# A change to a kernel

A Trainium2 kernel in Tile for eight cores. Each change is traced through the code before it is run; then its result is given, and at the end why.

## The inputs

From the reference program:

~~~python
kernel_name = 'mk_seq_preln_d1_jaxref_r8_710799'
~~~

The reference program's inputs, by name, type and shape, before any split over the cores:

~~~text
L0_attn_hidden_states: bfloat16 [8, 256, 128]
L0_attn_Wq: bfloat16 [128, 128]
L0_attn_Wk: bfloat16 [128, 128]
L0_attn_Wv: bfloat16 [128, 128]
L0_attn_Wb: bfloat16 [4, 128]
L0_attn_qconv_w: bfloat16 [128, 4]
L0_attn_kconv_w: bfloat16 [128, 4]
L0_attn_vconv_w: bfloat16 [128, 4]
L0_attn_fir_short_w: bfloat16 [4, 32, 3]
L0_attn_fir_long_w: bfloat16 [4, 32, 63]
L0_attn_gate_w1: bfloat16 [256, 160]
L0_attn_gate_b1: bfloat16 [256]
L0_attn_gate_w2: bfloat16 [16, 256]
L0_attn_log_temp: bfloat16 [4]
L0_attn_base_bias: bfloat16 [4, 4]
L0_attn_floor_raw: bfloat16 [4, 4]
L0_attn_onorm_w: bfloat16 [32]
L0_attn_Wo: bfloat16 [128, 128]
L0_ffn_Wg: bfloat16 [128, 8]
L0_ffn_W11: bfloat16 [8, 128, 256]
L0_ffn_W12: bfloat16 [8, 128, 256]
L0_ffn_W2: bfloat16 [8, 256, 128]
~~~

## The kernel

This version passes the check below. Parts that the changes do not touch are left out, as marked.

~~~python
import numpy as np
import ml_dtypes
import concourse.bass as bass
import concourse.tile as tile
from concourse import mybir
from concourse.libnrt import PhysicalAddress, get_dma_mask_from_physical, logical_to_physical_core_id
BF = mybir.dt.bfloat16
F32 = mybir.dt.float32
ALU = mybir.AluOpType
AF = mybir.ActivationFunctionType
AX = mybir.AxisListType
EPS_LN = 1e-5
def input_shard_spec():
    return {"L0_attn_hidden_states": (("core_a", "core_b", "hbm"), None, None)}
def _consts():
    p = np.arange(128)[:, None]
    f = np.arange(128)[None, :]
    same = (p // 32) == (f // 32)
    cols = {}
    parts = []
    off = 0
    def add(name, a):
        nonlocal off
        full = np.zeros((128, a.shape[1]), np.float32)
        full[: a.shape[0]] = a
        cols[name] = (off, a.shape[0], a.shape[1])
        parts.append(full)
        off += a.shape[1]
    hs = ((p // 32) == np.arange(4)[None, :]).astype(np.float32)
    i32 = np.arange(32)[None, :]
    add("ident", (p == f).astype(np.float32))
    add("hsel", hs)
    add("negL", -(i32 < (p % 32)).astype(np.float32))
    add("r32", (i32 == (p % 32)).astype(np.float32))
    add("bd", same.astype(np.float32))
    add("maskP", ((p % 32) <= i32).astype(np.float32))
    add("negI", -(p == f).astype(np.float32))
    add("cent", (p == f) - same / 32.0)
    add("hsel32", hs / 32.0)
    add("cen128", (p == f) - np.full((128, 128), 1 / 128.0))
    add("avg", np.full((128, 128), 1 / 128.0))
    for pi in (3, 1, 0):
        for s in range(2):
            m = np.zeros((128, 32), np.float32)
            for h in range(4):
                m[h * 32:(h + 1) * 32, 8 * pi + 2 * h + s] = 1 / 32.0
            add(f"sel{pi}{s}", m)
    add("rep32", (np.arange(32)[:, None] == (f % 32)).astype(np.float32))
    add("ones", np.ones((1, 128), np.float32))
    return np.concatenate(parts, 1), cols
WARM = 6
SEQ = (
# ... lines 53 to 55 left out
HOW = "vpvvvpva"
def kernel(tc, ins, outs):
# ... lines 58 to 61 left out
    CW = carr.shape[1]
    CA = 196
    V, S, P, T = nc.vector, nc.scalar, nc.gpsimd, nc.tensor
    LNEXP = "natural_log_exp_and_others"
    with tc.sbuf_pool(name="sb", bufs=1) as sb:
        ob = sb.tile([128, 2, 128], BF, name="ob")
        every = sb.tile([128, 7, 256], BF, name="every")
# ... lines 69 to 89 left out
def _body(tc, nc, g, ctab, ccols, CW, CA, V, S, P, T, LNEXP, sb, ob):
    with tc.psum_pool(name="ps", bufs=1) as pp:
        def ps(shape, dt=F32):
            return pp.tile(shape, dt, name="ps", tag="ps", bufs=8)
        late = _attn(tc, nc, g, ctab, ccols, CW, CA, V, S, P, T, LNEXP, sb, ps)
        _tail(tc, nc, g, ctab, ccols, CW, CA, V, S, P, T, LNEXP, sb, ps, ob, late)
def _attn(tc, nc, g, ctab, ccols, CW, CA, V, S, P, T, LNEXP, sb, ps):
    def st(shape, dt, name, **k):
        return sb.tile(shape, dt, name=name, **k)
    def mm(out, lhsT, rhs, start=True, stop=True):
        T.matmul(out, lhsT, rhs, start=start, stop=stop, skip_group_check=True)
    xt = st([128, 2, 128], BF, "xt")
    ct = st([128, CW], BF, "ct")
    W3 = st([128, 3, 128], BF, "W3")
    cw = st([128, 3, 4], BF, "cw")
    wb = st([4, 128], BF, "wb")
    fw = st([128, 68], BF, "fw")
    P.memset(fw[:, 0:65:64], 0.0)
    gw1 = st([128, 2, 160], BF, "gw1")
    gw2 = st([16, 256], BF, "gw2")
    b1b = st([128, 2], BF, "b1b")
    row = st([1, 36], BF, "row")
    selp = st([128, 6, 128], BF, "selp")
    P.memset(selp[:, :, 32:128], 0.0)
    onw = st([32, 1], BF, "onw")
    wo = st([128, 128], BF, "wo")
    xp = st([128, 2, 128], BF, "xp")
    wg = st([128, 8], BF, "wg")
    w11 = st([128, 8, 256], BF, "w11")
    w12 = st([128, 8, 256], BF, "w12")
    w2 = st([128, 8, 2, 128], BF, "w2")
    S.dma_start(cw[:, 0, :], g["a_kconv_w"][:, :])
    S.dma_start(row[:, 0:4], g["a_log_temp"].unsqueeze(0))
    D = nc.sync.dma_start
    D(xt[:], g["a_hidden_states"][0].rearrange("(t p) d -> p t d", p=128))
# ... lines 125 to 128 left out
    D(wb[:], g["a_Wb"][:, :])
    D(cw[:, 2, :], g["a_qconv_w"][:, :])
    D(W3[:, 2, :], g["a_Wq"][:, :])
    D(fw[:, 1:64], g["a_fir_long_w"].rearrange("h d k -> (h d) k"))
    D(fw[:, 65:68], g["a_fir_short_w"].rearrange("h d k -> (h d) k"))
    D(ct[:, CA:CW], ctab[:, CA:CW])
    so = ccols["sel30"][0]
    D(selp[:, :, 0:32], ctab[:, so:so + 192].rearrange("p (a b) -> p a b", a=6))
    D(row[:, 4:20], g["a_floor_raw"].rearrange("h p -> (h p)").unsqueeze(0))
    D(row[:, 20:36], g["a_base_bias"].rearrange("h p -> (h p)").unsqueeze(0))
    D(gw1[:], g["a_gate_w1"].rearrange("(a p) c -> p a c", p=128))
    D(gw2[:], g["a_gate_w2"][:, :])
    D(b1b[:], g["a_gate_b1"].rearrange("(a p) -> p a", p=128))
    D(onw[:], g["a_onorm_w"].unsqueeze(1))
    D(wo[:], g["a_Wo"][:, :])
    D(xp[:], g["a_hidden_states"][0].rearrange("(p t) d -> p t d", t=2))
    D(wg[:], g["f_Wg"][:, :])
    D(w11[:], g["f_W11"].rearrange("e h i -> h e i"))
    D(w12[:], g["f_W12"].rearrange("e h i -> h e i"))
    D(w2[:], g["f_W2"].rearrange("e (a p) h -> p e a h", p=128))
    def C(name):
        o, rows, w = ccols[name]
        return ct[0:rows, o:o + w]
    ident = C("ident")
    warm = st([128, 512], BF, "warm")
    V.memset(warm[:], 0.0)
# ... lines 155 to 157 left out
    P.memset(epsc[:, 0:1], EPS_LN)
    P.memset(epsc[:, 1:2], 1e-6)
    xnT = st([128, 3 + 256], BF, "xnT")
    PB = st([128, 4, 318], BF, "PB")
    vpad = PB[:, 3, :]
    vT = PB[:, 3, 62:318]
    P.memset(xnT[:, 0:3], 0.0)
    P.memset(PB[:, 3, 0:62], 0.0)
    km = st([128, 8, 128], BF, "km")
    PTx = st([128, 4, 2, 128], BF, "PTx")
    V.memset(km[:], 0.0)
    V.memset(PTx[:], 0.0)
    S.preload_act_table_set(LNEXP)
    wps = ps([128, 512])
    for i in range(WARM):
# ... lines 173 to 182 left out
    S.activation(rs[:], mv[:, :, 1], AF.Ln, bias=epsc[:, 0:1])
    V.scalar_tensor_tensor(ga[:, 0:4], row[:, 0:4], -1.0, row[:, 0:4], ALU.mult, ALU.max)
    S.activation(rs[:], rs[:], AF.Exp, scale=-0.5)
    S.activation(ga[:, 0:4], ga[:, 0:4], AF.Exp, scale=-1.0)
    xn = st([128, 2, 128], BF, "xn")
    for t in range(2):
        V.tensor_scalar(xn[:, t, :], xt[:, t, :], mv[:, t, 0:1], rs[:, t:t + 1], ALU.subtract, ALU.mult)
    dgs, wps3 = [], []
    def wtap_mm(j):
        wp = ps([128, 4, 128])
        mm(wp[:], W3[:, j, :], dgs[j][:])
        wps3.append(wp)
    def diag(j):
        dg = st([128, 4, 128], BF, f"dg{j}")
        P.affine_select(dg[:], cw[:, j, :].unsqueeze(2).to_broadcast([128, 4, 128]),
                        [[0, 4], [1, 128]], ALU.is_equal, 0.0, base=0, channel_multiplier=-1)
        dgs.append(dg)
    M17 = st([128, 32, 17], BF, "M17")
    diag(0)
    diag(1)
    diag(2)
    P.tensor_copy(M17[:], C("r32").unsqueeze(2).to_broadcast([128, 32, 17]))
    w1s = st([128, 256], BF, "w1s")
    P.memset(w1s[:], 0.0)
    nh = st([128, 8], F32, "nh")
    P.memset(nh[:], -0.5)
    Vs = st([128, 4, 316], BF, "Vs")
    P.memset(Vs[:, :, 0:60], 0.0)
    FW = st([128, 4, 17], BF, "FW")
    Wd = st([128, 4, 32, 17], BF, "Wd")
    wt = [st([128, 4, 128], BF, f"wt{j}") for j in range(3)]
    def warmers(n, N=512):
        wps = ps([128, 512])
        for _ in range(n):
            mm(wps[:, 0:N], warm[:, 0:128], warm[:, 0:N])
    wtap_mm(0)
    warmers(1)
    S.copy(wt[0][:], wps3[0][:])
    S.activation(ga[:, 0:4], ga[:, 0:4], AF.Ln, bias=1.0)
    S.preload_act_table_set("silu_and_others")
    tp = ps([128, 2, 128], BF)
    for t in range(2):
        T.transpose(tp[:, t, :], xn[:, t, :], ident)
    V.tensor_copy(xnT[:, 3:259], tp[:].rearrange("p t d -> p (t d)"))
    V.scalar_tensor_tensor(gr[:, 0:4], row[:, 0:4], 0.0, ga[:, 0:4], ALU.max, ALU.add)
    V.tensor_scalar(gr[:, 0:4], gr[:, 0:4], 1e-4, None, ALU.add)
    V.reciprocal(gr[:, 0:4], gr[:, 0:4])
    wbp = ps([128, 4], BF)
    wbT = st([128, 4], BF, "wbT")
    flp = []
    def fwt():
        FWp = ps([128, 4, 17])
        for s in range(4):
            for h in range(4):
                mm(FWp[32 * s:32 * s + 32, h, :], ident[:, 32 * h:32 * h + 32], fw[:, s:s + 65:4], start=(h == 0))
        S.copy(FW[:], FWp[:])
    def fwd(h, E):
        E.tensor_tensor(Wd[:, h], FW[:, h, :].unsqueeze(1).to_broadcast([128, 32, 17]), M17[:], ALU.mult)
    def vsh(x):
        vp = ps([128, 2, 256])
        for hh in range(2):
            h = 2 * x + hh
            for s in range(4):
                mm(vp[32 * s:32 * s + 32, hh, :], ident[:, 32 * h:32 * h + 32], vpad[:, 59 + s:315 + s], start=(hh == 0))
        vsp.append(vp)
    def vsh_ev(x):
        S.copy(Vs[:, 2 * x:2 * x + 2, 60:316], vsp[x][:])
    vsp = []
    firq = list(range(17))
    def fill(n):
        if not flp:
            flp.append(ps([128, 2, 256]))
        fl = flp[0]
        for _ in range(n):
            if not firq:
                return
            m = firq.pop(0)
            for h in range(4):
                hs = slice(32 * h, 32 * h + 32)
                if m < 16:
                    mm(fl[hs, 1, :], Wd[:, h, :, m], Vs[:, h, 4 * m:4 * m + 256], start=(m == 0))
                else:
                    mm(fl[hs, 0, :], Wd[:, h, :, m], Vs[:, h, 60:316], start=False)
    kT = st([128, 256], BF, "kT")
    qT = st([128, 256], BF, "qT")
    cps = []
    def conv(j):
        cp = ps([128, 256])
        for t in range(4):
            mm(cp[:], wt[j][:, t, :], xnT[:, t:t + 256], start=(t == 0), stop=(t == 3))
        cps.append(cp)
    conv(0)
    S.activation(kT[:], cps[0][:], AF.Silu)
    T.transpose(wbp[:], wb[:], ident[0:4, 0:4])
    V.tensor_copy(wbT[:], wbp[:])
    wtap_mm(1)
    S.copy(wt[1][:], wps3[1][:])
    wtap_mm(2)
    small = ps([128, 2, 2, 4])
    for t in range(2):
        mm(small[:, 0, t, :], xnT[:, 3 + 128 * t:131 + 128 * t], wbT[:], start=(t == 0))
    k2 = st([128, 256], BF, "k2")
    V.tensor_mul(k2[:], kT[:], kT[:])
    beta = st([128, 8], F32, "beta")
    S.activation(beta[:], small[:, 0].rearrange("p a b -> p (a b)"), AF.Tanh, scale=0.5)
    S.copy(wt[2][:], wps3[2][:])
    def gram(rhs):
        G = [ps([128, 2, 32]) for _ in range(4)]
        for t in range(2):
            for c in range(4):
                for h in range(4):
                    hs, cs = slice(32 * h, 32 * h + 32), slice(128 * t + 32 * c, 128 * t + 32 * c + 32)
                    mm(G[h][32 * c:32 * c + 32, t, :], kT[hs, cs], rhs[hs, cs])
        return G
    GQ = gram(kT)
    skp = ps([128, 2, 4])
    for t in range(2):
        mm(skp[:, t, :], k2[:, 128 * t:128 * t + 128], C("hsel"))
    ktp = ps([128, 2, 128], BF)
    for t in range(2):
        T.transpose(ktp[:, t, :], kT[:, 128 * t:128 * t + 128], ident)
    conv(1)
    S.activation(vT, cps[1][:], AF.Silu)
    A1 = st([128, 4, 2, 32], F32, "A1")
    nL = C("negL").unsqueeze(1).to_broadcast([128, 2, 32])
    V.tensor_tensor(A1[:, 0], GQ[0][:], nL, ALU.mult)
    V.tensor_tensor(A1[:, 1], GQ[1][:], nL, ALU.mult)
    ske = st([128, 8], F32, "ske")
    V.tensor_scalar(ske[:], skp[:].rearrange("p a b -> p (a b)"), 1e-6, None, ALU.add)
    rk = st([128, 8], F32, "rk")
    P.tensor_tensor(rk[:], ske[:], nh[:], ALU.pow)
    V.tensor_tensor(A1[:, 2], GQ[2][:], nL, ALU.mult)
    dd = st([128, 8], F32, "dd")
    V.reciprocal(dd[:], ske[:])
    V.tensor_tensor(A1[:, 3], GQ[3][:], nL, ALU.mult)
    V.tensor_scalar(beta[:], beta[:], 1.0, 0.5, ALU.add, ALU.mult)
    V.tensor_mul(dd[:], dd[:], beta[:])
    fwt()
    conv(2)
    S.activation(qT[:], cps[2][:], AF.Silu)
    S.activation(gr[:, 4:20], row[:, 4:20], AF.Tanh, scale=0.5)
    vtp = ps([128, 2, 128], BF)
    for t in range(2):
        T.transpose(vtp[:, t, :], vT[:, 128 * t:128 * t + 128], ident)
    X = st([128, 4, 2, 96], BF, "X", tag="X", bufs=2)
    AT = st([128, 4, 2, 32], BF, "AT", tag="AT", bufs=2)
    ddb = dd[:].rearrange("p (t h) -> p h t", t=2).unsqueeze(3).to_broadcast([128, 4, 2, 32])
    rkb = rk[:].rearrange("p (t h) -> p h t", t=2).unsqueeze(3).to_broadcast([128, 4, 2, 32])
    V.tensor_tensor(X[:, :, :, 0:32], A1[:], ddb, ALU.mult)
    V.transpose(AT[:], X[:, :, :, 0:32])
    V.tensor_tensor(X[:, :, :, 64:96], ktp[:].rearrange("p t (h d) -> p h t d", h=4), ddb, ALU.mult)
    kt = st([128, 2, 128], BF, "kt")
    q2 = st([128, 256], BF, "q2")
    P.tensor_scalar(gr[:, 4:20], gr[:, 4:20], 1.0, 0.025, ALU.add, ALU.mult)
    V.tensor_mul(rk[:], rk[:], beta[:])
    V.tensor_copy(kt[:], ktp[:])
    V.tensor_tensor(X[:, :, :, 32:64], vtp[:].rearrange("p t (h d) -> p h t d", h=4), rkb, ALU.mult)
    V.tensor_mul(q2[:], qT[:], qT[:])
    fwd(0, P)
    fwd(1, P)
    W = _gate_weights(tc, C, S, V, P, T, mm, ps, st, ident, gw1, gw2, b1b, row, onw, wo, xt, one1, gr, w1s, wg)
    W["mm"](0)
    PQ = gram(qT)
    PT = st([128, 4, 2, 32], BF, "PT")
    for h in range(4):
        S.copy(PT[:, h], PQ[h][:])
    P.tensor_tensor(PT[:].rearrange("p h t d -> p (h t) d"), PT[:].rearrange("p h t d -> p (h t) d"),
                    C("maskP").unsqueeze(1).to_broadcast([128, 8, 32]), ALU.mult)
    for c in range(4):
        q = slice(32 * c, 32 * c + 32)
        P.tensor_copy(PTx[q, :, :, q], PT[q])
    W["ev"](0)
    fwd(2, V)
    rq = st([128, 256], F32, "rq")
    sqe = st([128, 8], F32, "sqe")
    rqh = st([128, 2, 8], BF, "rqh")
    P4 = st([128, 2, 128, 4], BF, "P4")
    prods = st([128, 4, 4, 256], BF, "prods")
    paths = [PB[:, i, 62:318] for i in range(4)]
    mps = []
    for it in range(5):
        lo = 0 if it < 4 else 32
        SQ = []
        for x in range(2):
            sqt = ps([128, 2, 2, 96])
            hs = slice(2 * x, 2 * x + 2)
            for c in range(4):
                q = slice(32 * c, 32 * c + 32)
                mm(sqt[q, :, :, 32:96], ident[q, q], X[q, hs, :, 32:96], start=True, stop=False)
            for hh in range(2):
                for t in range(2):
                    for c in range(4):
                        q = slice(32 * c, 32 * c + 32)
                        mm(sqt[q, hh, t, lo:96], AT[q, 2 * x + hh, t, :], X[q, 2 * x + hh, t, lo:96], start=False)
            SQ.append(sqt)
            if x == 1 and it < 2:
                vsh(it)
            if x == 0 and it in (2, 4):
                fill(3)
            elif x == 0 and it == 3:
                for i in range(2):
                    mps.append(ps([128, 4, 128]))
                    mm(mps[i][:], ident, C("negI").unsqueeze(1).to_broadcast([128, 4, 128]), start=True, stop=False)
        Xn = st([128, 4, 2, 96], BF, "X", tag="X", bufs=2)
        if it < 4:
            ATn = st([128, 4, 2, 32], BF, "AT", tag="AT", bufs=2)
            S.copy(Xn[:, 0:2, :, 0:32], SQ[0][:, :, :, 0:32])
            S.copy(Xn[:, 0:2, :, 32:96], SQ[0][:, :, :, 32:96])
            V.transpose(ATn[:, 0:2], Xn[:, 0:2, :, 0:32])
            V.tensor_copy(Xn[:, 2:4, :, 0:32], SQ[1][:, :, :, 0:32])
            V.transpose(ATn[:, 2:4], Xn[:, 2:4, :, 0:32])
            if it < 2:
                vsh_ev(it)
            elif it == 2:
                W["ev"](1)
            S.copy(Xn[:, 2:4, :, 32:96], SQ[1][:, :, :, 32:96])
            q = slice(32 * it, 32 * it + 32)
            V.tensor_copy(km[q, it:8:4, :], kt[q, :, :])
            if it == 1:
                fwd(3, V)
            AT = ATn
        else:
            V.tensor_copy(Xn[:, 0:2, :, 32:96], SQ[0][:, :, :, 32:96])
            S.copy(Xn[:, 2:4, :, 32:96], SQ[1][:, :, :, 32:96])
            fill(5)
            S.copy(P4[:, :, :, 3], vtp[:])
        X = Xn
        if it == 0:
            sq = ps([128, 2, 4])
            for t in range(2):
                mm(sq[:, t, :], q2[:, 128 * t:128 * t + 128], C("hsel"))
            V.tensor_scalar(sqe[:], sq[:].rearrange("p a b -> p (a b)"), 1e-6, None, ALU.add)
            P.tensor_tensor(sqe[:], sqe[:], nh[:], ALU.pow)
            P.tensor_copy(rqh[:, 0, :], sqe[:])
            P.tensor_tensor(rqh[:, 1, :], sqe[:], rqh[:, 0, :], ALU.subtract)
            W["norms"]()
            W["rep"]()
        elif it == 1:
            W["mm"](1)
            P.tensor_mul(prods[:, 3, 3, :], paths[3], paths[3])
    MT = st([128, 8, 128], BF, "MT")
    Bp = ps([128, 8, 32])
    def U(h, t):
        return X[:, h, t, 32:64]
    def Wk(h, t):
        return X[:, h, t, 64:96]
    def bmm(c):
        for h in range(4):
            mm(Bp[32 * h:32 * h + 32, c, :], km[:, c, 32 * h:32 * h + 32], U(h, c // 4), start=(c == 0), stop=False)
    bmm(0)
    for t in range(2):
        for h in range(4):
            mm(mps[t][32 * h:32 * h + 32, :, 32 * h:32 * h + 32], Wk(h, t), km[:, 4 * t:4 * t + 4, 32 * h:32 * h + 32], start=False, stop=True)
        for c in range(max(1, 4 * t), min(4 * t + 4, 7)):
            bmm(c)
    fill(3)
    rqp = ps([128, 256])
    Sc = st([128, 8, 32], BF, "Sc")
    V.tensor_copy(Sc[:, 1, :], Bp[:, 0, :])
    S.mul(MT[:, 1, :], mps[0][:, 1, :], -1.0)
    S.mul(MT[:, 2:4, :], mps[0][:, 2:4, :], -1.0)
    S.mul(MT[:, 4:7, :], mps[1][:, 0:3, :], -1.0)
    SBD = st([128, 8, 128], BF, "SBD")
    Qn = st([128, 256], BF, "Qn")
    def sbd(c):
        V.tensor_tensor(SBD[:, c, :].rearrange("p (h d) -> p h d", h=4), Sc[:, c, :].unsqueeze(1).to_broadcast([128, 4, 32]),
                        C("bd").rearrange("p (h d) -> p h d", h=4), ALU.mult)
    def intra(O, part):
        for t in range(2):
            for h in range(4):
                mm(O[32 * h:32 * h + 32, 128 * t:128 * t + 128], (U, Wk)[part](h, t), PTx[:, h, t, :], start=(t == 0), stop=False)
    def squared(src):
        cpx = ps([128, 256])
        mm(cpx[:], C("cent"), src)
        s2 = st([128, 256], BF, "s2", tag="s2", bufs=4)
        S.activation(s2[:], cpx[:], AF.Square)
        return s2
    def p4(i):
        pt_ = ps([128, 2, 128], BF)
        for t in range(2):
            T.transpose(pt_[:, t, :], paths[i][:, 128 * t:128 * t + 128], ident)
        return pt_
    def step(c):
        mm(Bp[:, c, :], MT[:, c, :], Sc[:, c, :], start=False, stop=True)
    def evac(c):
        V.tensor_copy(Sc[:, c + 1, :], Bp[:, c, :])
        if c < 6:
            sbd(c + 1)
    step(1)
    sbd(1)
    for t in range(2):
        for a in range(2):
            for h in range(4):
                mm(rqp[32 * h:32 * h + 32, 128 * t:128 * t + 128], rqh[:, a, 4 * t + h:4 * t + h + 1].to_broadcast([128, 32]), ident, start=(t == 0 and a == 0))
    S.copy(rq[:], rqp[:])
    W["ev"](2)
    S.preload_act_table_set("gelu_and_others")
    W["router"]()
    evac(1)
    step(2)
    Qp = ps([128, 256])
    intra(Qp, 1)
    fill(2)
    W["mm"](2)
    W["ev"](3)
    evac(2)
    step(3)
    fill(17)
    S.copy(PB[:, 0:2, 62:318], flp[0][:])
    evac(3)
    V.tensor_tensor(Qn[:], qT[:], Qp[:], ALU.subtract)
    step(4)
    op = ps([128, 256])
    intra(op, 0)
    s2s = {3: squared(paths[3])}
    evac(4)
    step(5)
    s2s[1] = squared(paths[1])
    s2s[0] = squared(paths[0])
    hps = [ps([128, 256]) for _ in range(2)]
    for a in range(2):
        mm(hps[a][:], W["w1x"][:, 128 * a:128 * a + 128], xnT[:, 3:259], start=True, stop=False)
    evac(5)
    step(6)
    for c in range(1, 7):
        mm(op[:, 32 * c:32 * c + 32], SBD[:, c, :], Qn[:, 32 * c:32 * c + 32], start=False)
    stp = ps([128, 256])
    for n, pi in enumerate((3, 1, 0)):
        mm(stp[:], selp[:, 2 * n, :], paths[pi], start=(n == 0), stop=False)
    evac(6)
    for h in range(4):
        hs = slice(32 * h, 32 * h + 32)
        mm(op[hs, 224:256], Sc[hs, 7, :], Qn[hs, 224:256], start=False)
    dT = paths[2]
    V.tensor_tensor(dT, op[:], rq[:], ALU.mult)
    for n, pi in enumerate((3, 1, 0)):
        mm(stp[:], selp[:, 2 * n + 1, :], s2s[pi][:], start=False, stop=(n == 2))
    s2d = squared(dT)
    stt = st([128, 256], BF, "stt")
    V.tensor_copy(stt[:], stp[:])
    for a in range(2):
        cs = slice(128 * a, 128 * a + 128)
# ... lines 525 to 527 left out
def _tail(tc, nc, g, ctab, ccols, CW, CA, V, S, P, T, LNEXP, sb, ps, ob, L):
    st, mm, C, ident, W, paths, PB, dT, squared, s2d, P4, xp, epsc, wg, w11, w12, w2, p4, warm, prods, hps, vtp = (
        L[k] for k in "st mm C ident W paths PB dT squared s2d P4 xp epsc wg w11 w12 w2 p4 warm prods hps vtp".split())
    def warmers(n, N=512):
        wps = ps([128, 512])
        for _ in range(n):
            mm(wps[:, 0:N], warm[:, 0:128], warm[:, 0:N])
    hmT = st([128, 2, 256], BF, "hmT")
    p40 = p4(0)
    p41 = p4(1)
    S.copy(P4[:, :, :, 0], p40[:])
    lgp = ps([128, 2, 16])
    for t in range(2):
        mm(lgp[:, t, :], C("ones"), W["brow"][:], start=(t == 0), stop=False)
    for a in range(2):
        cs = slice(128 * a, 128 * a + 128)
        mm(hps[a][:], W["w1d"][:, 1, cs], s2d[:], start=False, stop=True)
        S.activation(hmT[:, a, :], hps[a][:], AF.Gelu, bias=W["b1"][:, a:a + 1])
    S.preload_act_table_set(LNEXP)
    p42 = p4(2)
    Gp = ps([128, 2, 4, 4, 4])
    def gmm(i, j):
        for t in range(2):
            for a, b in ({(i, j), (j, i)}):
                mm(Gp[:, t, a, b, :], prods[:, i, j, 128 * t:128 * t + 128], C("hsel32"))
    for i, j in ((0, 0), (0, 3)):
        P.tensor_mul(prods[:, i, j, :], paths[i], paths[j])
    P.tensor_mul(prods[:, 1, 3, :], paths[1], paths[3])
    V.tensor_tensor(prods[:, 2, :, :], PB[:, :, 62:318], dT.unsqueeze(1).to_broadcast([128, 4, 256]), ALU.mult)
    V.tensor_tensor(prods[:, 1, 0:2, :], PB[:, 0:2, 62:318], paths[1].unsqueeze(1).to_broadcast([128, 2, 256]), ALU.mult)
    V.tensor_copy(P4[:, :, :, 2], p42[:])
    V.tensor_copy(P4[:, :, :, 1], p41[:])
    for i, j in ((3, 3), (0, 0), (0, 3), (2, 0), (2, 1), (2, 2), (2, 3)):
        gmm(i, j)
# ... lines 562 to 568 left out
    mx = st([128, 8], F32, "mx")
    V.tensor_reduce(mx[:], lgv, AX.X, ALU.max)
    lg = st([128, 8, 4], F32, "lg")
    V.tensor_tensor(lg[:], lgv, mx[:].unsqueeze(2).to_broadcast([128, 8, 4]), ALU.subtract)
    ex = st([128, 8, 4], F32, "ex")
    S.activation(ex[:], lg[:], AF.Exp)
    Gs_ = st([128, 2, 4, 4, 4], F32, "Gsb")
    V.tensor_scalar(Gs_[:], Gp[:], 1e-5, None, ALU.add)
    se = st([128, 8], F32, "se")
    V.reduce_sum(se[:], ex[:], axis=AX.X)
    fl = st([128, 8, 4], F32, "fl")
    V.tensor_tensor(fl[:], W["floor"].rearrange("p (h k) -> p h k", h=4).unsqueeze(1).to_broadcast([128, 2, 4, 4]),
                    se[:].unsqueeze(2).to_broadcast([128, 8, 4]), ALU.mult)
# ... lines 582 to 616 left out
        cs = slice(128 * t, 128 * t + 128)
# ... lines 618 to 625 left out
        cs = slice(128 * t, 128 * t + 128)
# ... lines 627 to 658 left out
    def gate(e):
        gs[e] = ps([128, 2, 256])
        for a in range(2):
            mm(gs[e][:, a, :], w11[:, e, 128 * a:128 * a + 128], xmT[:])
    def silu(e):
        sgs[e] = st([128, 2, 256], BF, "sg", tag="sg", bufs=8)
        S.activation(sgs[e][:], gs[e][:], AF.Silu)
    def srep(r):
        ss[r] = ps([128, 2, 256], BF)
        for j in range(2):
            for t in range(2):
                T.transpose(ss[r][:, j, 128 * t:128 * t + 128], sc[:, t, 2 * r + j:2 * r + j + 1].to_broadcast([128, 128]), ident)
    def xscale(r):
        V.tensor_tensor(xs[:, 2 * r:2 * r + 2, :], xmT[:].unsqueeze(1).to_broadcast([128, 2, 256]), ss[r][:], ALU.mult)
    def value(e):
        vs[e] = ps([128, 2, 256])
        for a in range(2):
            mm(vs[e][:, a, :], w12[:, e, 128 * a:128 * a + 128], xs[:, e, :])
    def vcopy(e):
        vb = st([128, 2, 256], BF, "vb", tag="vb", bufs=4)
        S.copy(vb[:], vs[e][:])
        vs[e] = vb
    def prod(e):
        ffs[e] = st([128, 2, 256], BF, "ff", tag="ff", bufs=8)
        E = {"v": V, "a": V, "p": P}[HOW[e]]
        E.tensor_tensor(ffs[e][:], sgs[e][:], vs[e][:], ALU.mult)
    left = list(range(8))
    def down(e):
        left.remove(e)
        for t in range(2):
            for a in range(2):
                mm(yacc[t][:], ffs[e][:, a, t:256:2], w2[:, e, a, :], start=False, stop=(not left and a == 1))
# ... lines 691 to 695 left out
def _gate_weights(tc, C, S, V, P, T, mm, ps, st, ident, gw1, gw2, b1b, row, onw, wo, xt, one1, gr, w1s, wg):
    W = {}
    W["w1x"] = st([128, 256], BF, "w1x")
    W["w1s"] = w1s
    W["w1d"] = st([128, 2, 256], BF, "w1d")
    W["w2T"] = st([128, 2, 16], BF, "w2T")
    W["b1"] = st([128, 2], F32, "b1")
    W["woT"] = st([128, 128], BF, "woT")
    W["woTc"] = st([128, 128], BF, "woTc")
    W["xT"] = st([128, 256], BF, "xT")
    W["brow"] = st([1, 16], BF, "brow")
    rt = st([128, 21], F32, "rt")
    wgc = st([128, 8], F32, "wgc")
    wgh = st([128, 2, 8], BF, "wgh")
    w2s = st([128, 32], F32, "w2s")
    P.tensor_copy(W["b1"][:], b1b[:])
    wrep = st([128, 2, 2, 4, 32], BF, "wrep")
    def repl():
        for a in range(2):
            for s in range(2):
                P.tensor_copy(wrep[:, a, s, :, :], gw1[:, a, 144 + s:152:2].unsqueeze(2).to_broadcast([128, 4, 32]))
    bank = {}
    def norms():
        mm(bank[0][:, 288:308], one1[:], gr[:], start=False)
    def wmm(i):
        if i == 0:
            b1 = ps([128, 512])
            for t in range(2):
                mm(b1[:, 128 * t:128 * t + 128], xt[:, t, :], ident, start=(t == 0))
            for a in range(2):
                mm(b1[:, 256 + 16 * a:272 + 16 * a], gw2[:, 128 * a:128 * a + 128], ident[0:16, 0:16], start=False)
            mm(b1[:, 308:309], C("rep32"), onw[:], start=False)
            b2 = ps([128, 2, 2, 128])
            for a in range(2):
                mm(b2[:, 0, a, :], gw1[:, a, 0:128], ident, start=(a == 0))
            for a in range(2):
                mm(b2[0:32, 1, a, :], gw1[:, a, 128:160], ident, start=False)
            bank[0], bank[1] = b1, b2
        elif i == 1:
            wop = ps([128, 3, 128])
            mm(wop[:, 0, :], wo[:], ident, start=True)
            mm(wop[:, 1, :], wo[:], C("cen128"), start=False)
            mm(wop[:, 2, 0:8], C("cen128"), wg[:], start=False)
            bank[2] = wop
        else:
            wdp = ps([128, 2, 256])
            for a in range(2):
                for s in range(2):
                    mm(wdp[:, s, 128 * a:128 * a + 128], wrep[:, a, s, :, :], ident, start=(a == 0 and s == 0))
            bank[3] = wdp
    def evac(i):
        if i == 0:
            S.copy(W["w1x"][:], bank[1][:, 0].rearrange("p a b -> p (a b)"))
            S.copy(W["w1s"][0:32, :], bank[1][0:32, 1].rearrange("p a b -> p (a b)"))
        elif i == 1:
            S.copy(W["xT"][:], bank[0][:, 0:256])
            S.copy(w2s[:], bank[0][:, 256:288])
            S.copy(rt[:], bank[0][:, 288:309])
        elif i == 2:
            S.copy(wgc[:], bank[2][:, 2, 0:8])
            P.tensor_copy(wgh[:, 0, :], wgc[:])
            P.tensor_tensor(wgh[:, 1, :], wgc[:], wgh[:, 0, :], ALU.subtract)
            S.activation(W["woT"][:], bank[2][:, 0, :], AF.Copy, scale=rt[:, 20:21])
            S.activation(W["woTc"][:], bank[2][:, 1, :], AF.Copy, scale=rt[:, 20:21])
            V.tensor_tensor(W["w2T"][:].rearrange("p a (h k) -> p a h k", h=4), w2s[:].rearrange("p (a h k) -> p a h k", a=2, h=4),
                            rt[:, 0:4].unsqueeze(1).unsqueeze(3).to_broadcast([128, 2, 4, 4]), ALU.mult)
            V.tensor_tensor(W["brow"][:].rearrange("p (h k) -> p h k", h=4), row[:, 20:36].rearrange("p (h k) -> p h k", h=4),
                            rt[0:1, 0:4].unsqueeze(2).to_broadcast([1, 4, 4]), ALU.mult)
        else:
            S.mul(W["w1d"][:], bank[3][:], 1.0 / 32.0)
    def router():
        rp = ps([128, 8])
        for a in range(2):
            mm(rp[:], wo[:], wgh[:, a, :], start=(a == 0), stop=(a == 1))
        rm = st([128, 8], F32, "rwm")
        S.activation(rm[:], rp[:], AF.Copy, scale=rt[:, 20:21])
        W["woh"] = woh = st([128, 2, 8], BF, "woh")
        P.tensor_copy(woh[:, 0, :], rm[:])
        P.tensor_tensor(woh[:, 1, :], rm[:], woh[:, 0, :], ALU.subtract)
    W["router"], W["wgh"] = router, wgh
    W["norms"], W["rep"] = norms, repl
    W["mm"], W["ev"] = wmm, evac
# ... lines 778 to 780 left out
~~~

## The check

Each version is built for the chip and then run in the instruction-level simulator with its race detector on. The run must end, and the outputs must be finite and agree with the reference within bounds. A version can fail by a data race, a semaphore race, a deadlock, NaN or inf, wrong values, a read of memory that it has not written, or a refusal by the build. The simulator fills memory that was never written with NaN and refuses most reads of bytes that still belong to an earlier tile. Tile gives a tile its slot at its first write; tiles of one tag take their slots in the order in which the code first writes them, while other ready work may be reordered; a deadlock over slots is found when the kernel is built.

## Change 1, to the kernel above

~~~diff
--- before.py
+++ after.py
@@ -33,7 +33,7 @@
     add("negL", -(i32 < (p % 32)).astype(np.float32))
     add("r32", (i32 == (p % 32)).astype(np.float32))
     add("bd", same.astype(np.float32))
-    add("maskP", ((p % 32) <= i32).astype(np.float32))
+    add("maskQ", (same & (p <= f)).astype(np.float32))
     add("negI", -(p == f).astype(np.float32))
     add("cent", (p == f) - same / 32.0)
     add("hsel32", hs / 32.0)
@@ -103,8 +103,9 @@
     W3 = st([128, 3, 128], BF, "W3")
     cw = st([128, 3, 4], BF, "cw")
     wb = st([4, 128], BF, "wb")
-    fw = st([128, 68], BF, "fw")
-    P.memset(fw[:, 0:65:64], 0.0)
+    fs = st([128, 3], BF, "fs")
+    FW = st([128, 4, 16], BF, "FW")
+    P.memset(FW[0:32, :, 0:1], 0.0)
     gw1 = st([128, 2, 160], BF, "gw1")
     gw2 = st([16, 256], BF, "gw2")
     b1b = st([128, 2], BF, "b1b")
@@ -129,23 +130,23 @@
     D(wb[:], g["a_Wb"][:, :])
     D(cw[:, 2, :], g["a_qconv_w"][:, :])
     D(W3[:, 2, :], g["a_Wq"][:, :])
-    D(fw[:, 1:64], g["a_fir_long_w"].rearrange("h d k -> (h d) k"))
-    D(fw[:, 65:68], g["a_fir_short_w"].rearrange("h d k -> (h d) k"))
     D(ct[:, CA:CW], ctab[:, CA:CW])
+    D(row[:, 4:20], g["a_floor_raw"].rearrange("h p -> (h p)").unsqueeze(0))
+    D(gw1[:], g["a_gate_w1"].rearrange("(a p) c -> p a c", p=128))
+    D(gw2[:], g["a_gate_w2"][:, :])
+    D(fs[:], g["a_fir_short_w"].rearrange("h d k -> (h d) k"))
+    fl_ = g["a_fir_long_w"].rearrange("h d k -> d h k")
+    D(FW[0:32, :, 1:16], fl_[:, :, 0:15])
+    for s in range(1, 4):
+        D(FW[32 * s:32 * s + 32, :, :], fl_[:, :, 16 * s - 1:16 * s + 15])
     so = ccols["sel30"][0]
     D(selp[:, :, 0:32], ctab[:, so:so + 192].rearrange("p (a b) -> p a b", a=6))
-    D(row[:, 4:20], g["a_floor_raw"].rearrange("h p -> (h p)").unsqueeze(0))
-    D(row[:, 20:36], g["a_base_bias"].rearrange("h p -> (h p)").unsqueeze(0))
-    D(gw1[:], g["a_gate_w1"].rearrange("(a p) c -> p a c", p=128))
-    D(gw2[:], g["a_gate_w2"][:, :])
     D(b1b[:], g["a_gate_b1"].rearrange("(a p) -> p a", p=128))
     D(onw[:], g["a_onorm_w"].unsqueeze(1))
+    D(row[:, 20:36], g["a_base_bias"].rearrange("h p -> (h p)").unsqueeze(0))
     D(wo[:], g["a_Wo"][:, :])
     D(xp[:], g["a_hidden_states"][0].rearrange("(p t) d -> p t d", t=2))
     D(wg[:], g["f_Wg"][:, :])
-    D(w11[:], g["f_W11"].rearrange("e h i -> h e i"))
-    D(w12[:], g["f_W12"].rearrange("e h i -> h e i"))
-    D(w2[:], g["f_W2"].rearrange("e (a p) h -> p e a h", p=128))
     def C(name):
         o, rows, w = ccols[name]
         return ct[0:rows, o:o + w]
@@ -158,15 +159,14 @@
     P.memset(epsc[:, 0:1], EPS_LN)
     P.memset(epsc[:, 1:2], 1e-6)
     xnT = st([128, 3 + 256], BF, "xnT")
-    PB = st([128, 4, 318], BF, "PB")
+    PB = st([128, 4, 320], BF, "PB")
     vpad = PB[:, 3, :]
-    vT = PB[:, 3, 62:318]
+    vT = PB[:, 3, 64:320]
     P.memset(xnT[:, 0:3], 0.0)
-    P.memset(PB[:, 3, 0:62], 0.0)
+    P.memset(PB[:, 3, 0:64], 0.0)
     km = st([128, 8, 128], BF, "km")
     PTx = st([128, 4, 2, 128], BF, "PTx")
     V.memset(km[:], 0.0)
-    V.memset(PTx[:], 0.0)
     S.preload_act_table_set(LNEXP)
     wps = ps([128, 512])
     for i in range(WARM):
@@ -197,19 +197,18 @@
         P.affine_select(dg[:], cw[:, j, :].unsqueeze(2).to_broadcast([128, 4, 128]),
                         [[0, 4], [1, 128]], ALU.is_equal, 0.0, base=0, channel_multiplier=-1)
         dgs.append(dg)
-    M17 = st([128, 32, 17], BF, "M17")
+    M16 = st([128, 32, 16], BF, "M16")
     diag(0)
     diag(1)
     diag(2)
-    P.tensor_copy(M17[:], C("r32").unsqueeze(2).to_broadcast([128, 32, 17]))
+    P.tensor_copy(M16[:], C("r32").unsqueeze(2).to_broadcast([128, 32, 16]))
     w1s = st([128, 256], BF, "w1s")
     P.memset(w1s[:], 0.0)
     nh = st([128, 8], F32, "nh")
     P.memset(nh[:], -0.5)
-    Vs = st([128, 4, 316], BF, "Vs")
-    P.memset(Vs[:, :, 0:60], 0.0)
-    FW = st([128, 4, 17], BF, "FW")
-    Wd = st([128, 4, 32, 17], BF, "Wd")
+    fs32 = st([128, 3], F32, "fs32")
+    Vs = st([128, 4, 272], BF, "Vs")
+    Wd = st([128, 4, 32, 16], BF, "Wd")
     wt = [st([128, 4, 128], BF, f"wt{j}") for j in range(3)]
     def warmers(n, N=512):
         wps = ps([128, 512])
@@ -230,39 +229,19 @@
     wbp = ps([128, 4], BF)
     wbT = st([128, 4], BF, "wbT")
     flp = []
-    def fwt():
-        FWp = ps([128, 4, 17])
-        for s in range(4):
-            for h in range(4):
-                mm(FWp[32 * s:32 * s + 32, h, :], ident[:, 32 * h:32 * h + 32], fw[:, s:s + 65:4], start=(h == 0))
-        S.copy(FW[:], FWp[:])
     def fwd(h, E):
-        E.tensor_tensor(Wd[:, h], FW[:, h, :].unsqueeze(1).to_broadcast([128, 32, 17]), M17[:], ALU.mult)
-    def vsh(x):
-        vp = ps([128, 2, 256])
-        for hh in range(2):
-            h = 2 * x + hh
-            for s in range(4):
-                mm(vp[32 * s:32 * s + 32, hh, :], ident[:, 32 * h:32 * h + 32], vpad[:, 59 + s:315 + s], start=(hh == 0))
-        vsp.append(vp)
-    def vsh_ev(x):
-        S.copy(Vs[:, 2 * x:2 * x + 2, 60:316], vsp[x][:])
-    vsp = []
-    firq = list(range(17))
+        E.tensor_tensor(Wd[:, h], FW[:, h, :].unsqueeze(1).to_broadcast([128, 32, 16]), M16[:], ALU.mult)
+    firq = list(range(16))
     def fill(n):
         if not flp:
-            flp.append(ps([128, 2, 256]))
+            flp.append(ps([128, 256]))
         fl = flp[0]
         for _ in range(n):
             if not firq:
                 return
             m = firq.pop(0)
             for h in range(4):
-                hs = slice(32 * h, 32 * h + 32)
-                if m < 16:
-                    mm(fl[hs, 1, :], Wd[:, h, :, m], Vs[:, h, 4 * m:4 * m + 256], start=(m == 0))
-                else:
-                    mm(fl[hs, 0, :], Wd[:, h, :, m], Vs[:, h, 60:316], start=False)
+                mm(fl[32 * h:32 * h + 32, :], Wd[:, h, :, m], Vs[:, h, m:m + 256], start=(m == 0))
     kT = st([128, 256], BF, "kT")
     qT = st([128, 256], BF, "qT")
     cps = []
@@ -286,18 +265,16 @@
     beta = st([128, 8], F32, "beta")
     S.activation(beta[:], small[:, 0].rearrange("p a b -> p (a b)"), AF.Tanh, scale=0.5)
     S.copy(wt[2][:], wps3[2][:])
-    def gram(rhs):
-        G = [ps([128, 2, 32]) for _ in range(4)]
-        for t in range(2):
-            for c in range(4):
-                for h in range(4):
-                    hs, cs = slice(32 * h, 32 * h + 32), slice(128 * t + 32 * c, 128 * t + 32 * c + 32)
-                    mm(G[h][32 * c:32 * c + 32, t, :], kT[hs, cs], rhs[hs, cs])
-        return G
-    GQ = gram(kT)
+    GQ = [ps([128, 2, 32]) for _ in range(4)]
     skp = ps([128, 2, 4])
     for t in range(2):
-        mm(skp[:, t, :], k2[:, 128 * t:128 * t + 128], C("hsel"))
+        for c in range(4):
+            for h in range(4):
+                hs, cs = slice(32 * h, 32 * h + 32), slice(128 * t + 32 * c, 128 * t + 32 * c + 32)
+                mm(GQ[h][32 * c:32 * c + 32, t, :], kT[hs, cs], kT[hs, cs])
+        if t == 0:
+            for u in range(2):
+                mm(skp[:, u, :], k2[:, 128 * u:128 * u + 128], C("hsel"))
     ktp = ps([128, 2, 128], BF)
     for t in range(2):
         T.transpose(ktp[:, t, :], kT[:, 128 * t:128 * t + 128], ident)
@@ -317,10 +294,14 @@
     V.tensor_tensor(A1[:, 3], GQ[3][:], nL, ALU.mult)
     V.tensor_scalar(beta[:], beta[:], 1.0, 0.5, ALU.add, ALU.mult)
     V.tensor_mul(dd[:], dd[:], beta[:])
-    fwt()
     conv(2)
     S.activation(qT[:], cps[2][:], AF.Silu)
     S.activation(gr[:, 4:20], row[:, 4:20], AF.Tanh, scale=0.5)
+    for s in range(4):
+        D(Vs[32 * s:32 * s + 32, :, 0:271], PB[:, 3, 16 * s + 1:16 * s + 272].rearrange("(h d) j -> d h j", h=4))
+    D(w11[:], g["f_W11"].rearrange("e h i -> h e i"))
+    D(w12[:], g["f_W12"].rearrange("e h i -> h e i"))
+    D(w2[:], g["f_W2"].rearrange("e (a p) h -> p e a h", p=128))
     vtp = ps([128, 2, 128], BF)
     for t in range(2):
         T.transpose(vtp[:, t, :], vT[:, 128 * t:128 * t + 128], ident)
@@ -340,25 +321,29 @@
     V.tensor_mul(q2[:], qT[:], qT[:])
     fwd(0, P)
     fwd(1, P)
+    P.tensor_copy(fs32[:], fs[:])
+    P.tensor_scalar(PB[:, 0, 64:320], PB[:, 3, 62:318], fs32[:, 0:1], None, ALU.mult)
+    for k in (1, 2):
+        P.scalar_tensor_tensor(PB[:, 0, 64:320], PB[:, 3, 62 + k:318 + k], fs32[:, k:k + 1], PB[:, 0, 64:320], ALU.mult, ALU.add)
     W = _gate_weights(tc, C, S, V, P, T, mm, ps, st, ident, gw1, gw2, b1b, row, onw, wo, xt, one1, gr, w1s, wg)
+    PTr = st([128, 4, 2, 128], BF, "PTr")
+    for x in range(2):
+        PQ = ps([128, 2, 2, 128])
+        for hh in range(2):
+            hs = slice(64 * x + 32 * hh, 64 * x + 32 * hh + 32)
+            for t in range(2):
+                cs = slice(128 * t, 128 * t + 128)
+                mm(PQ[:, hh, t, :], kT[hs, cs], qT[hs, cs])
+        S.copy(PTr[:, 2 * x:2 * x + 2], PQ[:])
+    P4 = st([128, 2, 128, 4], BF, "P4")
+    S.copy(P4[:, :, :, 3], vtp[:])
     W["mm"](0)
-    PQ = gram(qT)
-    PT = st([128, 4, 2, 32], BF, "PT")
-    for h in range(4):
-        S.copy(PT[:, h], PQ[h][:])
-    P.tensor_tensor(PT[:].rearrange("p h t d -> p (h t) d"), PT[:].rearrange("p h t d -> p (h t) d"),
-                    C("maskP").unsqueeze(1).to_broadcast([128, 8, 32]), ALU.mult)
-    for c in range(4):
-        q = slice(32 * c, 32 * c + 32)
-        P.tensor_copy(PTx[q, :, :, q], PT[q])
-    W["ev"](0)
-    fwd(2, V)
     rq = st([128, 256], F32, "rq")
     sqe = st([128, 8], F32, "sqe")
     rqh = st([128, 2, 8], BF, "rqh")
-    P4 = st([128, 2, 128, 4], BF, "P4")
+    rqx = st([128, 2, 8, 32], BF, "rqx")
     prods = st([128, 4, 4, 256], BF, "prods")
-    paths = [PB[:, i, 62:318] for i in range(4)]
+    paths = [PB[:, i, 64:320] for i in range(4)]
     mps = []
     for it in range(5):
         lo = 0 if it < 4 else 32
@@ -366,20 +351,14 @@
         for x in range(2):
             sqt = ps([128, 2, 2, 96])
             hs = slice(2 * x, 2 * x + 2)
-            for c in range(4):
-                q = slice(32 * c, 32 * c + 32)
-                mm(sqt[q, :, :, 32:96], ident[q, q], X[q, hs, :, 32:96], start=True, stop=False)
+            mm(sqt[:, :, :, 32:96], ident, X[:, hs, :, 32:96], start=True, stop=False)
             for hh in range(2):
                 for t in range(2):
                     for c in range(4):
                         q = slice(32 * c, 32 * c + 32)
                         mm(sqt[q, hh, t, lo:96], AT[q, 2 * x + hh, t, :], X[q, 2 * x + hh, t, lo:96], start=False)
             SQ.append(sqt)
-            if x == 1 and it < 2:
-                vsh(it)
-            if x == 0 and it in (2, 4):
-                fill(3)
-            elif x == 0 and it == 3:
+            if x == 0 and it == 3:
                 for i in range(2):
                     mps.append(ps([128, 4, 128]))
                     mm(mps[i][:], ident, C("negI").unsqueeze(1).to_broadcast([128, 4, 128]), start=True, stop=False)
@@ -391,21 +370,16 @@
             V.transpose(ATn[:, 0:2], Xn[:, 0:2, :, 0:32])
             V.tensor_copy(Xn[:, 2:4, :, 0:32], SQ[1][:, :, :, 0:32])
             V.transpose(ATn[:, 2:4], Xn[:, 2:4, :, 0:32])
-            if it < 2:
-                vsh_ev(it)
-            elif it == 2:
-                W["ev"](1)
             S.copy(Xn[:, 2:4, :, 32:96], SQ[1][:, :, :, 32:96])
+            W["ev"](it)
             q = slice(32 * it, 32 * it + 32)
             V.tensor_copy(km[q, it:8:4, :], kt[q, :, :])
-            if it == 1:
-                fwd(3, V)
+            if it in (1, 2):
+                fwd(it + 1, V)
             AT = ATn
         else:
             V.tensor_copy(Xn[:, 0:2, :, 32:96], SQ[0][:, :, :, 32:96])
             S.copy(Xn[:, 2:4, :, 32:96], SQ[1][:, :, :, 32:96])
-            fill(5)
-            S.copy(P4[:, :, :, 3], vtp[:])
         X = Xn
         if it == 0:
             sq = ps([128, 2, 4])
@@ -415,11 +389,11 @@
             P.tensor_tensor(sqe[:], sqe[:], nh[:], ALU.pow)
             P.tensor_copy(rqh[:, 0, :], sqe[:])
             P.tensor_tensor(rqh[:, 1, :], sqe[:], rqh[:, 0, :], ALU.subtract)
+            P.tensor_copy(rqx[:], rqh[:].unsqueeze(3).to_broadcast([128, 2, 8, 32]))
             W["norms"]()
             W["rep"]()
-        elif it == 1:
-            W["mm"](1)
-            P.tensor_mul(prods[:, 3, 3, :], paths[3], paths[3])
+            for i, j in ((3, 3), (0, 0), (0, 3)):
+                P.tensor_mul(prods[:, i, j, :], paths[i], paths[j])
     MT = st([128, 8, 128], BF, "MT")
     Bp = ps([128, 8, 32])
     def U(h, t):
@@ -429,19 +403,20 @@
     def bmm(c):
         for h in range(4):
             mm(Bp[32 * h:32 * h + 32, c, :], km[:, c, 32 * h:32 * h + 32], U(h, c // 4), start=(c == 0), stop=False)
-    bmm(0)
     for t in range(2):
         for h in range(4):
             mm(mps[t][32 * h:32 * h + 32, :, 32 * h:32 * h + 32], Wk(h, t), km[:, 4 * t:4 * t + 4, 32 * h:32 * h + 32], start=False, stop=True)
-        for c in range(max(1, 4 * t), min(4 * t + 4, 7)):
+        for c in range(4 * t, min(4 * t + 4, 7)):
             bmm(c)
-    fill(3)
-    rqp = ps([128, 256])
     Sc = st([128, 8, 32], BF, "Sc")
+    S.mul(MT[:, 1, :], mps[0][:, 1, :], -1.0)
     V.tensor_copy(Sc[:, 1, :], Bp[:, 0, :])
-    S.mul(MT[:, 1, :], mps[0][:, 1, :], -1.0)
     S.mul(MT[:, 2:4, :], mps[0][:, 2:4, :], -1.0)
     S.mul(MT[:, 4:7, :], mps[1][:, 0:3, :], -1.0)
+    mq = C("maskQ").unsqueeze(1).to_broadcast([128, 4, 128])
+    for x in range(2):
+        V.tensor_tensor(PTx[:, 2 * x:2 * x + 2].rearrange("p h t d -> p (h t) d"), PTr[:, 2 * x:2 * x + 2].rearrange("p h t d -> p (h t) d"), mq, ALU.mult)
+    rqp = ps([128, 256])
     SBD = st([128, 8, 128], BF, "SBD")
     Qn = st([128, 256], BF, "Qn")
     def sbd(c):
@@ -468,37 +443,38 @@
         V.tensor_copy(Sc[:, c + 1, :], Bp[:, c, :])
         if c < 6:
             sbd(c + 1)
+    fill(4)
     step(1)
     sbd(1)
+    W["mm"](1)
     for t in range(2):
         for a in range(2):
-            for h in range(4):
-                mm(rqp[32 * h:32 * h + 32, 128 * t:128 * t + 128], rqh[:, a, 4 * t + h:4 * t + h + 1].to_broadcast([128, 32]), ident, start=(t == 0 and a == 0))
+            mm(rqp[:, 128 * t:128 * t + 128], rqx[:, a, 4 * t:4 * t + 4, :], ident, start=(t == 0 and a == 0))
     S.copy(rq[:], rqp[:])
-    W["ev"](2)
     S.preload_act_table_set("gelu_and_others")
-    W["router"]()
     evac(1)
+    fill(3)
     step(2)
     Qp = ps([128, 256])
     intra(Qp, 1)
-    fill(2)
+    W["ev"](4)
+    evac(2)
+    fill(3)
+    step(3)
     W["mm"](2)
-    W["ev"](3)
-    evac(2)
-    step(3)
-    fill(17)
-    S.copy(PB[:, 0:2, 62:318], flp[0][:])
+    W["ev"](5)
+    fill(6)
+    S.copy(PB[:, 1, 64:320], flp[0][:])
     evac(3)
     V.tensor_tensor(Qn[:], qT[:], Qp[:], ALU.subtract)
     step(4)
     op = ps([128, 256])
     intra(op, 0)
     s2s = {3: squared(paths[3])}
+    s2s[0] = squared(paths[0])
     evac(4)
     step(5)
     s2s[1] = squared(paths[1])
-    s2s[0] = squared(paths[0])
     hps = [ps([128, 256]) for _ in range(2)]
     for a in range(2):
         mm(hps[a][:], W["w1x"][:, 128 * a:128 * a + 128], xnT[:, 3:259], start=True, stop=False)
@@ -550,11 +526,10 @@
         for t in range(2):
             for a, b in ({(i, j), (j, i)}):
                 mm(Gp[:, t, a, b, :], prods[:, i, j, 128 * t:128 * t + 128], C("hsel32"))
-    for i, j in ((0, 0), (0, 3)):
-        P.tensor_mul(prods[:, i, j, :], paths[i], paths[j])
     P.tensor_mul(prods[:, 1, 3, :], paths[1], paths[3])
-    V.tensor_tensor(prods[:, 2, :, :], PB[:, :, 62:318], dT.unsqueeze(1).to_broadcast([128, 4, 256]), ALU.mult)
-    V.tensor_tensor(prods[:, 1, 0:2, :], PB[:, 0:2, 62:318], paths[1].unsqueeze(1).to_broadcast([128, 2, 256]), ALU.mult)
+    W["router"]()
+    V.tensor_tensor(prods[:, 2, :, :], PB[:, :, 64:320], dT.unsqueeze(1).to_broadcast([128, 4, 256]), ALU.mult)
+    V.tensor_tensor(prods[:, 1, 0:2, :], PB[:, 0:2, 64:320], paths[1].unsqueeze(1).to_broadcast([128, 2, 256]), ALU.mult)
     V.tensor_copy(P4[:, :, :, 2], p42[:])
     V.tensor_copy(P4[:, :, :, 1], p41[:])
     for i, j in ((3, 3), (0, 0), (0, 3), (2, 0), (2, 1), (2, 2), (2, 3)):
@@ -717,6 +692,7 @@
     bank = {}
     def norms():
         mm(bank[0][:, 288:308], one1[:], gr[:], start=False)
+        mm(bank[0][:, 308:309], C("rep32"), onw[:], start=False)
     def wmm(i):
         if i == 0:
             b1 = ps([128, 512])
@@ -724,7 +700,6 @@
                 mm(b1[:, 128 * t:128 * t + 128], xt[:, t, :], ident, start=(t == 0))
             for a in range(2):
                 mm(b1[:, 256 + 16 * a:272 + 16 * a], gw2[:, 128 * a:128 * a + 128], ident[0:16, 0:16], start=False)
-            mm(b1[:, 308:309], C("rep32"), onw[:], start=False)
             b2 = ps([128, 2, 2, 128])
             for a in range(2):
                 mm(b2[:, 0, a, :], gw1[:, a, 0:128], ident, start=(a == 0))
@@ -745,13 +720,15 @@
             bank[3] = wdp
     def evac(i):
         if i == 0:
-            S.copy(W["w1x"][:], bank[1][:, 0].rearrange("p a b -> p (a b)"))
-            S.copy(W["w1s"][0:32, :], bank[1][0:32, 1].rearrange("p a b -> p (a b)"))
+            S.copy(W["xT"][:], bank[0][:, 0:256])
         elif i == 1:
-            S.copy(W["xT"][:], bank[0][:, 0:256])
             S.copy(w2s[:], bank[0][:, 256:288])
             S.copy(rt[:], bank[0][:, 288:309])
         elif i == 2:
+            S.copy(W["w1x"][:], bank[1][:, 0].rearrange("p a b -> p (a b)"))
+        elif i == 3:
+            S.copy(W["w1s"][0:32, :], bank[1][0:32, 1].rearrange("p a b -> p (a b)"))
+        elif i == 4:
             S.copy(wgc[:], bank[2][:, 2, 0:8])
             P.tensor_copy(wgh[:, 0, :], wgc[:])
             P.tensor_tensor(wgh[:, 1, :], wgc[:], wgh[:, 0, :], ALU.subtract)
~~~

### Trace

1. The hunks in order.
 - `_consts`: `maskP` (32 columns) becomes `maskQ` (128 columns).
 - Tiles: `fw` goes; `fs` and a DMA-filled `FW` `[128,4,16]` arrive, with a memset of `FW[0:32,:,0:1]`.
 - Loads are reordered; `w11`, `w12`, `w2` move later.
 - `PB` grows to 320 columns with the payload at 64; the `PTx` memset goes.
 - `M16`, `fs32`, `Vs` `[128,4,272]` and `Wd` with 16 taps; `fwt`, `vsh`, `vsh_ev` go; `fill` uses one `[128,256]` bank.
 - `gram` is inlined for `GQ`, with `skp` interleaved.
 - `Vs` is filled by four SBUF-to-SBUF DMAs; the short FIR moves to Pool.
 - `PQ` becomes two `[128,2,2,128]` banks copied to `PTr`; the mask is applied later by Vector.
 - The five-trip loop uses a full identity matmul; evacuations are split; `rqx` feeds `rqp`.
 - `fill`, `W["mm"]`, `W["ev"]`, `router`, `prods` and the `onw` matmul change place.

2. Constants. `CA = 196` must cover ident, hsel, negL and r32: 128+4+32+32 = 196, and `maskQ` lies after it. `ct` takes its width from `CW`, and the only reader of the old name was the removed `gram(qT)` masking. The split still falls at the same entry.

3. FIR arithmetic. `FW[32s+d,h,m]` holds long tap 16s+m-1; `Vs[32s+d,h,j]` should hold `PB` column 16s+1+j. For m and output t the sample is v[t+16s+m-63], and with k=16s+m-1 that is v[t+k-62], the old alignment. First: s=0, m=0 meets the zeroed tap. Last: s=3, m=15 is tap 62, the last of 63. Reads reach `Vs` column 15+255=270, and the DMA writes 0:271; column 271 is never read. The source ends at 48+272=320. `fill` takes 4+3+3+6=16, so the queue is emptied before `S.copy(PB[:, 1, 64:320], flp[0][:])`. `Wd[:,3]` is written at trip 2, before the first `fill`. Taps and counts agree.

4. How does the `Vs` DMA walk its source? `.rearrange("(h d) j -> d h j", h=4)` gives dim 0 of 32 partitions and a second dim that steps 32 whole partitions. The Trainium skill's page on DMA warns that an SBUF-side pattern whose non-leading dim steps whole partitions builds and runs but takes the partition from dim 0 alone, so heads 1 to 3 are fetched from unrelated bytes of the same row. On the chip this is wrong data. Whether the simulator reproduces that or follows the flat index cannot be told from the code, so this stays an open fault of uncertain visibility.

5. Short FIR. `PB[:,3,62+k:318+k]` gives v[t+k-2], weighted by `fs32[:,k:k+1]`, an fp32 per-partition scalar written from `fs`. `PB` row 0 is written before the `(0,0)` and `(0,3)` products at trip 0. Operands are all SBUF, so Pool may touch them.

6. `GQ`. For each h the row tile is `kT[hs, cs]` and the output bank is `GQ[h]`; c selects the output quadrant. Heads 0..3 use row groups 0, 32, 64, 96, each with its own bank. The interleaved `skp` matmuls contract 128 rows into a different bank. No two row tiles meet in one bank.

7. `PQ`. The lines are `PQ = ps([128, 2, 2, 128])` and `mm(PQ[:, hh, t, :], kT[hs, cs], qT[hs, cs])`. The size is 2·2·128·4 = 2048 bytes, exactly one bank. For x=0, hh=0, hs is 0:32, row group 0; for hh=1, hs is 32:64, row group 1. The stationary operand has 128 columns, so every matmul writes all four quadrants. Thus x=0 issues:
 - row tile 0, columns 0:128;
 - row tile 0, columns 128:256;
 - row tile 32, columns 256:384;
 - row tile 32, columns 384:512.
 All go to one bank. x=1 repeats this with row tiles 64 and 96. Repeated `start=True` is harmless, since it clears bits and not data and nothing accumulates.

8. Does anything order the second and third matmuls? Both are on TensorE and neither reads the other's output, so no semaphore stands between them. The Trainium skill's PSUM page says matmuls of different row tiles may not access one PSUM bank at the same time, that software must see to it, and that those of one tiling mode in one bank and quadrant raise the collision error when at least four fp32 columns are written; here there are 128. Matmuls of distinct row groups run concurrently with starts about 4 ns apart. Tile gives two TensorE instructions queue order only, which is stated to be insufficient across row tiles. The old `gram` used `G[h]`, one bank per row tile; the new `PQ` puts two in one. The conflict holds for both x.

9. The five-trip loop. `mm(sqt[:, :, :, 32:96], ident, ...)` uses all rows; then the 32-row matmuls write `sqt[q,...]` from row tile q. Different c write different quadrants, and the full-array matmul shares row groups with every one of them. `lo=0` columns were bit-cleared by the starting matmul and are overwritten. This does not repeat the `PQ` pattern.

10. Mask and `PTx`. `maskQ` is zero outside the 32-block and keeps p<=f inside. The Vector product writes all 128 columns for `2x:2x+2`, x=0,1, before `intra`; the missing memset is covered.

11. Evacuations. `norms` at trip 0 writes 288:308 and 308:309 of `bank[0]`; `ev(1)` reads them at trip 1. `ev(2)`, `ev(3)` free `bank[1]` by trip 3. `mm(1)` then `ev(4)`, `mm(2)` then `ev(5)`, and `router` after `wgh` and `rt`: each writer precedes its reader. After trip 4 the held slots are at most `Bp`, `fl`, `wop`, `rqp`, `Qp`, `wdp`, six of eight. In the tail `rp` follows `p40`, `p41`, `lgp`, `p42`; `p40` and `hps` have readers issued ahead of it. No slot cycle appears in the printed lines.

12. `rqx[:, a, 4*t:4*t+4, :]` spreads each head's value over 32 columns, giving output partition 32h+d as before.

13. Weighing. The `PQ` bank shared by two row tiles is a direct breach on adjacent matmuls and would be reported as a bank conflict. The `Vs` source pattern is earlier in program order but may be read flat by the simulator; if modelled as the chip, it would give foreign bytes or wrong values. The forecast is a PSUM bank conflict at `PQ`, with some doubt about how strictly overlapping row tiles are tracked.

Verdict before the run: it fails with a data race (chance of passing: 30 in 100).

### Result

The version was refused by the build.

~~~text
ValueError: I-340: Engine Pool is invalid for TensorScalarPtr instruction. Must be DVE. A scalar_tensor_tensor runs only on the Vector engine (DVE), and the compiler refuses the program. Use nc.vector.scalar_tensor_tensor
~~~

## Trying a fix

The message says that a `scalar_tensor_tensor` issued on Pool is refused, because it runs only on the Vector engine (DVE). The change adds one such line, inside `for k in (1, 2):`, where `P` is `nc.gpsimd`: it multiplies `PB[:, 3, 62 + k:318 + k]` by `fs32[:, k:k + 1]` and adds row 0 of `PB`. Step 5 asked only whether the operands lie in SBUF, not whether Pool has the operation. The `P.tensor_scalar` above it writes row 0 first and is a different operation, which the message's explanation does not name. A repair must supply the same multiply and add on a legal engine. `V` takes the line unchanged, without a scratch tile, and rounds row 0 at the same points. The other printed `scalar_tensor_tensor`, on `ga`, is already on `V`.

~~~diff
--- before.py
+++ after.py
@@ -325,5 +325,5 @@
     P.tensor_scalar(PB[:, 0, 64:320], PB[:, 3, 62:318], fs32[:, 0:1], None, ALU.mult)
     for k in (1, 2):
-        P.scalar_tensor_tensor(PB[:, 0, 64:320], PB[:, 3, 62 + k:318 + k], fs32[:, k:k + 1], PB[:, 0, 64:320], ALU.mult, ALU.add)
+        V.scalar_tensor_tensor(PB[:, 0, 64:320], PB[:, 3, 62 + k:318 + k], fs32[:, k:k + 1], PB[:, 0, 64:320], ALU.mult, ALU.add)
     W = _gate_weights(tc, C, S, V, P, T, mm, ps, st, ident, gw1, gw2, b1b, row, onw, wo, xt, one1, gr, w1s, wg)
     PTr = st([128, 4, 2, 128], BF, "PTr")
~~~

The two accumulations become legal, and Tile orders them after the Pool write of row 0 and before the Pool products that read it. Vector waits only for Pool work that needs no later Vector result, so no cycle arises. The refusal may have hidden other faults: the partition-stepping source of `Vs`, and the `PQ` bank written from two row tiles. Neither has been exercised by the check yet, so the chance stays moderate. Chance of passing: 52 in 100.

The patched version was refused by the build.

~~~text
ValueError: I-314: the build refuses the DMA traced at kernel.py:301. Dim 1 of its source access pattern on PB_159, [[1280, 32], [40960, 4], [1, 271]] ([step, count] in elements), steps 32 partitions, but only dim 0's step may select partitions of SB. Step partitions in dim 0 only: reorder the other side of the copy instead, or issue one DMA for each step of dim 1.
~~~

### A second try, on top of the first

The first fault is gone, and another that it hid now shows. Step 4 distrusted this source: `.rearrange("(h d) j -> d h j", h=4)` gives `[[1280, 32], [40960, 4], [1, 271]]`. A partition of `PB` holds 4·320 = 1280 elements, so 40960 = 32·1280 moves 32 partitions in dim 1, while only dim 0 may select partitions. The four `D(Vs[...])` lines share it; the `FW` loads read DRAM. One DMA per `s` and `h`, from `PB[32 * h:32 * h + 32, 3, ...]`, supplies the same bytes; reordering the other side cannot help, since both sides are SBUF. Step 8's breach, not in this message, is mended too: `PQ` takes row tiles 0 and 32, then 64 and 96, in one bank, so each `hh` gets its own bank.

~~~diff
--- before.py
+++ after.py
@@ -299,5 +299,6 @@
     S.activation(gr[:, 4:20], row[:, 4:20], AF.Tanh, scale=0.5)
     for s in range(4):
-        D(Vs[32 * s:32 * s + 32, :, 0:271], PB[:, 3, 16 * s + 1:16 * s + 272].rearrange("(h d) j -> d h j", h=4))
+        for h in range(4):
+            D(Vs[32 * s:32 * s + 32, h, 0:271], PB[32 * h:32 * h + 32, 3, 16 * s + 1:16 * s + 272])
     D(w11[:], g["f_W11"].rearrange("e h i -> h e i"))
     D(w12[:], g["f_W12"].rearrange("e h i -> h e i"))
@@ -329,11 +330,12 @@
     PTr = st([128, 4, 2, 128], BF, "PTr")
     for x in range(2):
-        PQ = ps([128, 2, 2, 128])
+        PQ = [ps([128, 2, 128]) for _ in range(2)]
         for hh in range(2):
             hs = slice(64 * x + 32 * hh, 64 * x + 32 * hh + 32)
             for t in range(2):
                 cs = slice(128 * t, 128 * t + 128)
-                mm(PQ[:, hh, t, :], kT[hs, cs], qT[hs, cs])
-        S.copy(PTr[:, 2 * x:2 * x + 2], PQ[:])
+                mm(PQ[hh][:, t, :], kT[hs, cs], qT[hs, cs])
+        for hh in range(2):
+            S.copy(PTr[:, 2 * x + hh], PQ[hh][:])
     P4 = st([128, 2, 128, 4], BF, "P4")
     S.copy(P4[:, :, :, 3], vtp[:])
~~~

Each of the sixteen copies now steps partitions in dim 0 only and moves 32 partitions of 271 elements, ending at column 320, so `Vs` is filled up to column 270 as before. The four `PQ` banks are each copied out before the next pair is written, so two more turns of the eight slots should close no cycle. Left are faults in parts that no run has reached: slot order late in the kernel, and values. Chance of passing: 77 in 100.

The patched version passed the check.

The run confirms that the patched version builds and passes; it was not run on a chip. The patch cures the fault, moving two short-FIR steps from Pool and issuing sixteen DMAs. No run tested the `PQ` split alone. Step 5 also checked alignment, not "only" memory. "The other printed" call omits `V.scalar_tensor_tensor(gr[:, 0:4], ...)`. With eight slots, `PQ` need not be "copied out before the next pair is written". Of the sixteen copies, only the four with `s = 3` end at column 320; for `s = 0`, `1` and `2` the source ends at 272, 288 and 304.

## Why change 1 failed

A `scalar_tensor_tensor` runs only on the Vector engine; the rule comes from the build's message. The printed lines of the first kernel kept to it: they use that operation only through `V`, and made the short path on TensorE at `m == 16`.

The second rule is that only dim 0 of an access pattern may select SBUF partitions. Before the change, `vsh` shifted the values with identity matmuls, one head at a time, so no DMA read `PB` across its partitions in a later dim.

On a chip. The build refuses this version, so no program exists and nothing reaches a chip.

The trace in hindsight. Step 5 went wrong. It checked the alignment of `v[t+k-2]`, the writer of `fs32` and the order before the products, then ended with "Operands are all SBUF, so Pool may touch them". Memory reach was taken for legality of the operation. That every printed `scalar_tensor_tensor` was on `V` called for a check, though it did not prove the refusal.

Step 4 found the second fault but took the pattern for one that builds, and left open only how the simulator would read it. The build refuses it.

Steps 7 and 8 hold: two row tiles write one `PQ` bank. No run tested this alone, since the first two versions were refused by the build and the patched version gives each `hh` its own bank.

Step 11 rightly says that `wgh` and `rt` feed `router` after their writers. Its list of the slots held after trip 4 is incomplete: `mps[0]` and `mps[1]` are still read there by the `S.mul` lines into `MT`, and `op`, `hps` and `stp` come later. The refusals did not turn on this.

Step 13 ranked run-time faults without first settling whether the build would accept each new instruction and access pattern.

To carry over. When a change moves arithmetic to Pool, check that Pool accepts each instruction as well as its operands' memory. A `scalar_tensor_tensor` is accepted only on the Vector engine, so moving one to Pool is refused before any hazard matters. Check a new DMA in the same way: on its SBUF side, only dim 0 may step partitions.
